# A change to a kernel

A Trainium2 kernel in raw Bass. Each change is traced through the code before it is run; then its result is given, and at the end why.

## The inputs

From the reference program:

~~~python
kernel_name = 'mk_conv_attn_hybrid_d2_conv_nhwc256_r2_813df9'
~~~

The reference program's inputs, by name, type and shape:

~~~text
x: float32 [2, 32, 32, 128]
L0_conv_qkv_w: float32 [128, 384]
L0_conv_qkv_b: float32 [384]
L0_conv_rpb: float32 [8, 13, 13]
L0_conv_proj_w: float32 [128, 128]
L0_conv_proj_b: float32 [128]
L0_conv_g1_w: float32 [128, 32]
L0_conv_g1_b: float32 [32]
L0_conv_g2_w: float32 [32, 1]
L0_conv_g2_b: float32 [1]
L0_conv_ln_g: float32 [128]
L0_conv_ln_b: float32 [128]
L1_attn_Wt: float32 [128, 32]
L1_attn_Wx: float32 [128, 32]
L1_attn_bh: float32 [32]
L1_attn_Wa: float32 [32, 1]
L1_attn_ba: float32 [1]
L1_ffn_gate_w: float32 [128, 8]
L1_ffn_gate_b: float32 [8]
L1_ffn_w1: float32 [8, 128, 512]
L1_ffn_b1: float32 [8, 512]
L1_ffn_w2: float32 [8, 512, 128]
L1_ffn_b2: float32 [8, 128]
~~~

## The kernel

This version passes the check below. Parts that the changes do not touch are left out, as marked.

~~~python
from contextlib import ExitStack
import numpy as np
import concourse.bass as bass
from concourse import mybir
F32 = mybir.dt.float32
I32 = mybir.dt.int32
U32 = mybir.dt.uint32
ALU = mybir.AluOpType
ACT = mybir.ActivationFunctionType
AX = mybir.AxisListType.X
P = 128
B, HT, WD, C = 2, 32, 32, 128
NT = B * HT * WD
L = HT * WD
ROWS = P // WD
NB = NT // P
BPI = NB // B
KW_ = 7
HALO = KW_ // 2
NH, HD = 8, 16
HP = 32
NG = 4
TOP, INNER, BOTTOM = range(3)
KEY_ROWS = (ROWS + 4, ROWS + 2 * HALO, ROWS + 4)
KEYS = tuple(rows * WD for rows in KEY_ROWS)
KMAX = KEYS[INNER]
CHUNKS = tuple(-(-k // P) for k in KEYS)
PW = CHUNKS[INNER] * P
# ... lines 29 to 35 stand in the diff
GH = C // 4
QPG = P // U
CH = 8
NE, FF = 8, 512
FC = FF // P
# ... lines 41 to 45 left out
HL = L // 2
BPH = BPI // 2
T = NB * CH
BIG = 1e30
FLT_MAX = float(np.finfo(np.float32).max)
SCALE = float(HD) ** -0.5
# ... lines 52 to 62 left out
def kind_of(j):
    return TOP if j % BPI == 0 else BOTTOM if j % BPI == BPI - 1 else INNER
# ... lines 65 to 71 left out
def chunks_before(rho):
    return sum(CHUNKS[kind_of(p // 2)] for p in range(rho))
# ... lines 74 to 81 left out
class Chain:
    def __init__(self, eng, sem):
        self.eng, self.sem, self.n = eng, sem, 0
    def __call__(self, instruction):
        self.n += 1
        instruction.then_inc(self.sem, 1)
        self.eng.wait_ge(self.sem, self.n)
    def end(self):
        self.eng.sem_clear(self.sem)
# ... lines 91 to 100 left out
def rsqrt_one(nc, link, y, half, w):
    link(nc.vector.tensor_scalar(w.bitcast(I32), half.bitcast(I32), 1, None, ALU.arith_shift_right))
    link(nc.vector.tensor_scalar(y.bitcast(I32), w.bitcast(I32), -1.0, float(0x5F3759DF - (1 << 22) - (1 << 31)), ALU.mult, ALU.add))
# ... lines 104 to 113 stand in the diff
        self.last = first + units - 1
GROUPS = []
# ... lines 116 to 122 left out
FINAL = {g.block: n for n, g in enumerate(GROUPS) if g.half != 0}
PEND = [GROUPS[FINAL[p]].last for p in range(NB)]
# ... lines 125 to 132 left out
def sums_at(t):
    img, keys_3 = T // 2, project_step(NB - 1) + 9
    gate = lambda u: -10 if u < 4 * BPH else KEYS_1 if u < img else KEYS_2 if u < img + 4 * BPH else keys_3
    return [u for u in range(T) if max(u - DEPTH + 1, gate(u)) == t]
def leasts_before(n):
    return n if GROUPS[n].half is None or (n and GROUPS[n - 1].half is None) else n - 1
# ... lines 139 to 154 stand in the diff
    return next((rho for rho in range(RS, NR) if step(rho) == t), None)
def block_at(t, step):
    return next((j for j in range(BS, NB) if step(j) == t), None)
def turn_at(t):
    return next(((rho, c) for rho in range(RS, NR) for c in range(CHUNKS[kind_of(rho // 2)])
                 if turn_step(rho, c) == t), None)
def query_block(t, phase):
    return next((p for p in range(NB) if PEND[p] + 1 + phase == t), None)
def group_end(t):
    return next((n for n, g in enumerate(GROUPS) if g.last + 1 == t), None)
# ... lines 165 to 180 stand in the diff
            return ctx.enter_context(nc.sbuf_tensor(name, shape, dt))
        def sem(name):
            return ctx.enter_context(nc.semaphore(name))
        cst = sb("cst", [P, CST_COLS])
        def c_(name, lo=0, hi=None):
            a, b = CST[name]
            return cst[:, a + lo:(a + hi if hi is not None else b)]
        xT = sb("xT", [P, NT])
        x_one = sb("x_one", [P, NB, C + 1])
        x_all = x_one[:, :, 0:C]
# ... lines 191 to 208 left out
        o += TILES * C
        high, low, fill, good = (front[:, o + i * 3 * C:o + (i + 1) * 3 * C].rearrange("p (n c) -> p n c", n=3)
# ... lines 211 to 224 stand in the diff
        w1 = back[:, 0:NE * FF].rearrange("p (e f) -> p e f", e=NE)
        w2 = back[:, NE * FF:2 * NE * FF].rearrange("p (e c d) -> p e c d", e=NE, c=FC)
        o = 2 * NE * FF
        b2w = back[:, o:o + TILES * C].rearrange("p (n c) -> p n c", n=TILES)
        o += TILES * C
# ... lines 230 to 236 stand in the diff
        gt = sb("gt", [P, NB])
        k4 = sb("k4", [P, NT])
        q4 = sb("q4", [P, B * L // QPG])
# ... lines 240 to 242 left out
        nmh = sb("nmh", [P, BPH])
        nml = sb("nml", [P, 1])
        nmin = sb("nmin", [P, 1])
# ... lines 246 to 271 left out
        ps = ctx.enter_context(nc.psum_tensor("ps", [P, 8 * 512], F32))
        def bank(i, lo=0, hi=512):
# ... lines 274 to 280 stand in the diff
        gz_done, gt_ready = sem("gz_done"), sem("gt_ready")
        s_done, n_ready, p_ready, pt_done = sem("s_done"), sem("n_ready"), sem("p_ready"), sem("pt_done")
        ptd_ready, pta_ready, pv_done = sem("ptd_ready"), sem("pta_ready"), sem("pv_done")
        ots_ready, z_done, rz_ready, zt_done = sem("ots_ready"), sem("z_done"), sem("rz_ready"), sem("zt_done")
        otn_ready, proj_done, y_ready = sem("otn_ready"), sem("proj_done"), sem("y_ready")
        pair_done = sem("pair_done")
        turn_done, turn_copied = sem("turn_done"), sem("turn_copied")
        sixth_done, sixth_read = sem("sixth_done"), sem("sixth_read")
        misc_done, misc_read, scratch_read = sem("misc_done"), sem("misc_read"), sem("scratch_read")
# ... lines 290 to 295 stand in the diff
        xn_ready, oh_ready, slot_ready = sem("xn_ready"), sem("oh_ready"), sem("slot_ready")
        blank_ready, blank_st, ld_b2 = sem("blank_ready"), sem("blank_st"), sem("ld_b2")
        t2_st = [sem(f"t2_st{i}") for i in range(2)]
        scattered = [sem(f"scattered{i}") for i in range(2)]
        ld_xe, ld_xr = [sem(f"ld_xe{i}") for i in range(4)], [sem(f"ld_xr{i}") for i in range(2)]
        xeT_done, xeT_ready = sem("xeT_done"), sem("xeT_ready")
        w1_done, h_out = sem("w1_done"), sem("h_out")
        w2_done, ye_ready, y_out = sem("w2_done"), sem("ye_ready"), sem("y_out")
# ... lines 304 to 312 stand in the diff
        def act_turned(rho, c):
            return chunks_before(rho) - rho + (1 if c == 0 else 2)
        def turn_bank(rho, c):
            return 4 + (chunks_before(rho) + c) % 2
        def probs_before(rho, c):
# ... lines 318 to 324 stand in the diff
        NEW_KEYS = [0, 4 * BPH, T // 2, T // 2 + 4 * BPH]
# ... lines 326 to 339 left out
        def _(sp):
# ... lines 341 to 362 stand in the diff
                    sp.dma_start(b2w, b2_d.rearrange("p (n c) -> p n c", n=TILES)).then_inc(ld_b2, 16)
                store(i)
            sp.wait_ge(h_used, T)
            for i in range(2):
                sp.wait_ge(scattered[i], 16 * NB // 2)
            def fetch(to, lo, hi, c0, c1, done):
                src = xbuf_d[lo * P:hi * P, c0:c1].rearrange("(n p) c -> p n c", p=P)
                sp.dma_start(to[:, lo:hi, :], src).then_inc(done, 16)
# ... lines 371 to 376 left out
            sp.wait_ge(out_st, 16 * TILES)
            for i in range(2):
                sp.wait_ge(t2_st[i], 16 * NB // 2)
        @block.gpsimd
        def _(pool):
# ... lines 382 to 418 left out
            def key_query_sums(u):
                g = GROUPS[GROUP_AT[u]]
                img, half = g.block // BPI, g.half
                if u >= DEPTH:
                    pool.wait_ge(h_used, u - DEPTH + 1)
                if u in NEW_KEYS:
                    pool.wait_ge(k4_ready, 1 + NEW_KEYS.index(u))
                    pool.wait_ge(q4_ready, 1 + NEW_KEYS.index(u))
# ... lines 427 to 433 left out
            def scatter(i):
# ... lines 435 to 437 left out
                nc.gpsimd.indirect_dma_start(xbuf_d, bass.IndirectOffsetOnAxis(ap=slots[i % 2][:, :], axis=0),
# ... lines 439 to 454 stand in the diff
                if t == middle + 5:
# ... lines 456 to 489 left out
        def _(pe):
# ... lines 491 to 530 left out
            def score_pair(rho, pair):
                pe.wait_ge(n_ready, NG * rho + 2 * pair)
# ... lines 533 to 535 left out
            def turn_probs(rho, c):
                j, r = divmod(rho, 2)
                if c == 0:
                    pe.wait_ge(p_ready, NG * (rho + 1))
                if c >= 2:
                    pe.wait_ge(pta_ready, act_turned(rho, 0))
                elif rho:
                    past = CHUNKS[kind_of((rho - 1) // 2)] - 2 + c
                    if past == 1:
                        pe.wait_ge(ptd_ready, rho)
                    else:
# ... lines 547 to 553 stand in the diff
                    pe.wait_ge(p_ready, NG * (rho + 1))
# ... lines 555 to 561 stand in the diff
                j, r = divmod(rho, 2)
                chunks = CHUNKS[kind_of(j)]
                for c in range(chunks):
                    for g in range(NG):
# ... lines 566 to 569 left out
            def values(rho):
                pe.wait_ge(ptd_ready, rho + 1)
                pe.wait_ge(pta_ready, act_turned(rho, 0 if CHUNKS[kind_of(rho // 2)] == 2 else 2))
# ... lines 573 to 589 left out
            def sums(j):
                pe.wait_ge(ots_ready, j + 1)
                if j:
                    pe.wait_ge(y_ready, j)
# ... lines 594 to 597 left out
            def misc_free(t):
                if misc_uses(t):
                    pe.wait_ge(misc_read, misc_uses(t))
                if scales_before(t):
                    pe.wait_ge(scratch_read, scales_before(t))
            def sums_late(t, j):
# ... lines 604 to 611 stand in the diff
                    last = nc.tensor.transpose(bank(7, (r + 1) * P, (r + 2) * P),
                                               rzx[j % 2][:, r * P:(r + 1) * P], c_("ident"))
# ... lines 614 to 617 left out
            def spread_late(t, j):
                pe.wait_ge(rz_ready, j + 1)
                misc_free(t)
                spread_sums(j).then_inc(misc_done, 1)
# ... lines 622 to 628 left out
                project_heads(j).then_inc(proj_done, 1)
# ... lines 630 to 635 stand in the diff
            pe.wait_ge(q_ready, 4)
# ... lines 637 to 647 left out
            for rho in range(RS):
# ... lines 649 to 653 left out
                    values(rho - 1)
# ... lines 655 to 685 stand in the diff
                if half == 0:
                    pe.wait_ge(h_ready, t + 1)
                    if t == 0:
                        pe.wait_ge(q4_ready, 1)
# ... lines 690 to 692 left out
                for at, _, keys, _, row, c in (tiles if keys_whole(t) else tiles[half * QPG:(half + 1) * QPG]):
                    to, at = (half, at + half * HL) if keys_whole(t) else (g.block % 2, at)
# ... lines 695 to 718 left out
                nc.tensor.transpose(bank(7, 3 * P, 4 * P), rec[p % 2][:, 0:C], c_("ident")).then_inc(misc_done, 1)
            def logits(t, p):
                misc_free(t)
                nc.tensor.matmul(bank(7, NH, NH + NE), xnT[:, :], c_("gate"), start=True, stop=True).then_inc(misc_done, 1)
            def counts(t, p):
# ... lines 724 to 727 left out
                nc.tensor.matmul(at, ones[:, :], osum[:, :], start=False, stop=True).then_inc(misc_done, 1)
            def keep_clock(n):
                for _ in range(n):
                    nc.tensor.matmul(bank(3, 0, P), c_("ident"), c_("tri"), start=True, stop=True)
            for t in range(begin(RS), END):
                rho = round_at(t, begin)
                if rho is not None:
                    if rho == RPI:
                        pe.wait_ge(q_ready, 8)
# ... lines 737 to 742 stand in the diff
                rho = round_at(t - 1, begin)
                if rho is not None:
                    score_pair(rho, 1)
                if t == begin(RS):
# ... lines 747 to 757 stand in the diff
                if t == ENTRY:
                    pe.wait_ge(n_ready, NG * RPI)
# ... lines 760 to 770 left out
                if t in ROWS_STEPS:
                    pe.wait_ge(turn_copied, turn_uses(t))
                    value_rows(3 + ROWS_STEPS.index(t), 4).then_inc(turn_done, 1)
# ... lines 774 to 779 left out
                j = block_at(t, project_step)
                if j is not None:
                    project_late(t, j)
                if t == KEYS_1:
# ... lines 784 to 791 stand in the diff
                if t == KEYS_2:
                    pe.wait_ge(n_ready, NG * NR)
                    key_half(2, 2)
                    query_columns(2, 3)
                if t == late_rows + 7:
                    pe.wait_ge(q4_ready, 3)
                    turn_tokens(3, 3)
                if t == late_rows + 8:
                    query_columns(3, 3)
# ... lines 801 to 818 stand in the diff
                    energies(t, 0)
                if turn_at(t):
                    turn_probs_late(*turn_at(t))
# ... lines 822 to 828 stand in the diff
            def turn_slots(q):
# ... lines 830 to 846 left out
            def second_product(e):
                pe.wait_ge(h_out, FC * (e + 1))
                for k, row, at, n in parts_of(e):
                    to = slot_bank(k)
# ... lines 851 to 868 left out
        def _(act):
            act.wait_ge(small_ready, 1)
            def query_rows(img, i, r, frm):
                act.wait_ge(q_done, 4 * img + 2 * i + r + 1)
                nc.scalar.activation(q_par[r][:, i * 512:(i + 1) * 512], bank(frm), ACT.Identity,
                                     bias=sbq[:, r:r + 1], scale=SCALE).then_inc(q_ready, 1)
            def soften(rho, gs):
                j, r = divmod(rho, 2)
# ... lines 877 to 883 stand in the diff
                if c == 0 and rho >= 2:
# ... lines 885 to 891 left out
            def tokens_out(half, frm):
                act.wait_ge(tT_done, half + 1)
                nc.scalar.activation(xT[:, half * 512:(half + 1) * 512], bank(frm), ACT.Copy).then_inc(tT_ready, 1)
            def keys_out(half, frm):
                act.wait_ge(k4_done, half + 1)
                nc.scalar.activation(k4[:, half * 512:(half + 1) * 512], bank(frm), ACT.Copy).then_inc(k4_ready, 1)
# ... lines 898 to 903 left out
            nc.scalar.activation(g1, bank(7), ACT.Relu, bias=c_("bg1")).then_inc(g1_ready, 1)
            for rho in range(RS):
                if rho >= 2 and rho % 2 == 0:
                    heads_out((rho - 2) // 2)
                if rho == 0:
                    act.wait_ge(gz_done, 1)
                    nc.scalar.activation(gt[:, :].rearrange("p (g k) -> p k g", g=NG),
                                         bank(7, 0, NB).rearrange("p (k g) -> p k g", g=NG), ACT.Tanh,
                                         bias=hg2b[:, :], scale=0.5).then_inc(gt_ready, 1)
# ... lines 913 to 923 stand in the diff
                nc.scalar.activation(ring[t % DEPTH], ring[t % DEPTH], ACT.Tanh).then_inc(h_ready, 1)
            def soften_main(p):
                act.wait_ge(least_ready, FINAL[p] + 1)
                lo = 0
                if GROUPS[FINAL[p]].half is not None:
                    lo = HL
                    nc.scalar.activation(pm[:, 0:HL], pmh[:, p % BPI, :], ACT.Exp, bias=nmin[:, :], scale=-1.0)
                nc.scalar.activation(pm[:, lo:L], pm[:, lo:L], ACT.Exp, bias=nmin[:, :], scale=-1.0).then_inc(pm_ready, 1)
# ... lines 932 to 952 stand in the diff
                    n, at = (3 - i) * P, (5 * q + 3 * i) * P
                    nc.scalar.activation(xeT[:, at:at + n], bank(4 + i, 0, n), ACT.Copy).then_inc(xeT_ready, 1)
            def rectified(e):
                if e >= 2:
                    act.wait_ge(w2_done, (e - 2) // 2 * 5 + (2 if e % 2 == 0 else 5))
                for c in range(FC):
                    act.wait_ge(w1_done, FC * e + c + 1)
                    nc.scalar.activation(h[e % 2][:, c, :], bank(c, 0, CAP), ACT.Relu,
                                         bias=c_("b1", e * FC + c, e * FC + c + 1)).then_inc(h_out, 1)
            def gate_exps(half):
                act.wait_ge(ld_xr[half], 16)
                nc.scalar.activation(lge[:, half * 10:(half + 1) * 10, :], xr[:, half * 10:(half + 1) * 10, C:C + NE],
                                     ACT.Exp).then_inc(ge_ready, 1)
# ... lines 966 to 976 left out
        def _(dve):
# ... lines 978 to 982 left out
            def key_rows(i, frm):
                dve.wait_ge(k_done, i + 1)
                at = i % 2 * 512
                nc.vector.tensor_scalar(kT[:, at:at + 512], bank(frm), c_("bk"), None, ALU.add).then_inc(k_ready, 1)
# ... lines 987 to 991 left out
            def value_rows(group, frm):
                img, n = divmod(4 * group, VB)
                return nc.vector.tensor_tensor(vals[:, n:n + 4, :, 0:HD],
                                               bank(frm).rearrange("p (n h d) -> p n h d", n=4, h=NH),
                                               c_("bv").rearrange("p (h d) -> p h d", h=NH)[:, None, :, :].broadcast_to(
                                                   [P, 4, NH, HD]), ALU.add).then_inc(v_ready, 1)
            def bias_score(rho, g, frm):
# ... lines 999 to 1012 stand in the diff
                    bias_score(rho, g, g)
            def bias_pair(rho, pair):
                dve.wait_ge(pair_done, 2 * (rho - RS) + pair + 1)
                for g in range(2 * pair, 2 * pair + 2):
                    bias_score(rho, g, 2 + g % 2)
            def turned(rho):
                dve.wait_ge(pt_done, chunks_before(rho) + 2)
# ... lines 1020 to 1022 left out
            def turned_late(rho, c):
                dve.wait_ge(turn_done, probs_before(rho, c) + 1)
                if rho < RS + 2:
                    dve.wait_ge(pv_done, rho - 1)
                else:
                    dve.wait_ge(sixth_done, sixth_writes(values_step(rho - 2)) + 1)
# ... lines 1029 to 1063 left out
            def gated_late(t, j):
                dve.wait_ge(misc_done, misc_uses(t + 1))
                gate_heads(j).then_inc(misc_read, 1)
            def heads_out_late(t, j):
                dve.wait_ge(sixth_done, sixth_writes(t + 1))
                nc.vector.tensor_copy(ots[j % 2][:, :], bank(6, 0, 2 * P)).then_inc(sixth_read, 1)
# ... lines 1070 to 1077 left out
            def scale(lo, hi, half, w):
                a = slice(lo, hi)
                link(nc.vector.tensor_scalar(half, mvs[:, a, 1], 1e-5, 0.5, ALU.add, ALU.mult))
                rsqrt_start(nc, link, lny[:, a], half, w)
# ... lines 1082 to 1088 stand in the diff
                for j in range(lo, hi):
                    last = nc.vector.tensor_scalar(to[:, j, :], y_all[:, j, :], mvs[:, j, 0:1], lny[:, j:j + 1],
# ... lines 1091 to 1093 left out
            def weigh_rows(lo, hi):
                rows = y_all[:, lo:hi, :]
                link(nc.vector.tensor_tensor(rows, rows, c_("lng")[:, None, :].broadcast_to([P, hi - lo, C]), ALU.mult))
                link(nc.vector.tensor_tensor(rows, rows, c_("lnb")[:, None, :].broadcast_to([P, hi - lo, C]), ALU.add))
                link.end()
            key_rows(0, 2)
# ... lines 1100 to 1106 stand in the diff
            dve.wait_ge(v_done, 3)
            value_rows(2, 6)
            nc.vector.memset(ones[:, :], 1.0)
            for rho in range(RS):
# ... lines 1111 to 1117 stand in the diff
                    link(nc.vector.tensor_scalar(gate[:, :], gt[:, :], 0.5, 0.5, ALU.mult, ALU.add))
                    dve.wait_ge(ld_rest, 16)
                    link(nc.vector.tensor_scalar(osum[:, :], c_("limit"), 0.5 + CAP, 1.0 / P, ALU.subtract, ALU.mult))
# ... lines 1121 to 1129 left out
                if rho == 8:
                    dve.wait_ge(y_ready, 3)
                    row_stats(0, 3)
                if rho == 9:
                    dve.wait_ge(y_ready, 4)
# ... lines 1135 to 1145 left out
            def key_query_sums(u):
                g = GROUPS[GROUP_AT[u]]
                img, half = g.block // BPI, g.half
                if u >= DEPTH:
                    dve.wait_ge(h_used, u - DEPTH + 1)
# ... lines 1151 to 1156 stand in the diff
                if half == 1 and img == 0:
                    base -= HL
# ... lines 1159 to 1164 left out
            def least(n):
# ... lines 1166 to 1168 left out
                if g.half == 0:
# ... lines 1170 to 1172 left out
                    nc.vector.tensor_tensor_reduce(out=pmh[:, k, :], in0=bank(p % 2), in1=c_("ba").broadcast_to([P, HL]),
                                                   scale=-1.0, scalar=3e38, op0=ALU.add, op1=ALU.min,
                                                   accum_out=nmh[:, k:k + 1]).then_inc(least_ready, 1)
                    return
                if p:
                    dve.wait_ge(turn_done, main_before(p - 1, 1) + 1)
                if g.half == 1:
# ... lines 1180 to 1186 stand in the diff
                nc.vector.tensor_tensor_reduce(out=pm[:, :], in0=ps[:, 0:L], in1=c_("ba").broadcast_to([P, L]),
                                               scale=-1.0, scalar=3e38, op0=ALU.add, op1=ALU.min,
                                               accum_out=nmin[:, :]).then_inc(least_ready, 1)
# ... lines 1190 to 1196 stand in the diff
                r = rec[p % 2]
                dve.wait_ge(sixth_done, sixth_writes(t + 1))
# ... lines 1199 to 1206 left out
                dve.sem_inc(sixth_read, 1)
# ... lines 1208 to 1233 left out
            def slotted(t, p):
                cum, oha, past = (bank(7, at, at + NE) for at in (NH + NE, 72, 80))
# ... lines 1236 to 1245 left out
                dve.sem_inc(misc_read, 1)
                link.end()
            def tokens_out(half, frm):
                dve.wait_ge(tT_done, half + 1)
                nc.vector.tensor_copy(xT[:, half * 512:(half + 1) * 512], bank(frm)).then_inc(tT_ready, 1)
            def keys_out(half, frm):
                dve.wait_ge(k4_done, half + 1)
                nc.vector.tensor_copy(k4[:, half * 512:(half + 1) * 512], bank(frm)).then_inc(k4_ready, 1)
            for t in range(begin(RS), END):
# ... lines 1255 to 1268 stand in the diff
                    keys_out(2, 2)
                    dve.wait_ge(q4_done, 3)
                    nc.vector.tensor_scalar(q4[:, 2 * P:3 * P], bank(3, 0, P), c_("bh"), None, ALU.add).then_inc(q4_ready, 1)
                if t == late_rows + 7:
                    tokens_out(3, 3)
                if t == late_rows + 8:
                    dve.wait_ge(q4_done, 4)
                    nc.vector.tensor_scalar(q4[:, 3 * P:4 * P], bank(3, 0, P), c_("bh"), None, ALU.add).then_inc(q4_ready, 1)
                if t == late_rows + 9:
                    keys_out(3, 3)
                if group_end(t) is not None:
                    least(group_end(t))
                for u in sums_at(t):
# ... lines 1282 to 1289 stand in the diff
                    bias_pair(rho, 1)
                if t == begin(RS):
                    inverse(BS - 1)
                if t == begin(RS) + 1:
# ... lines 1294 to 1305 left out
                if t in ROWS_STEPS:
                    dve.wait_ge(turn_done, turn_uses(t) + 1)
                    dve.wait_ge(sixth_done, sixth_writes(values_step(RPI - 1) + 1))
                    value_rows(3 + ROWS_STEPS.index(t), 4)
                    dve.wait_ge(v_ready, 4 + ROWS_STEPS.index(t))
# ... lines 1311 to 1319 left out
                    scaled_late(t, j)
# ... lines 1321 to 1348 stand in the diff
                    dve.sem_inc(ln_last, 1)
                    link.end()
                if t == project_step(7) + 1:
                    dve.wait_ge(misc_read, misc_uses(t))
# ... lines 1353 to 1356 left out
                if t == project_step(7) + 2:
# ... lines 1358 to 1362 left out
                    dve.sem_inc(t_ready[1], 1)
# ... lines 1364 to 1425 left out
def _layouts(i):
# ... lines 1427 to 1444 left out
    parts = {
# ... lines 1446 to 1453 left out
        "bh": col(np.tile(a["L1_attn_bh"], QPG)), "ba": rows(a["L1_attn_ba"]),
# ... lines 1455 to 1461 left out
    for j in (0, 1, BPI - 1):
        kind, r0 = kind_of(j), ROWS * j
        k0 = first_key(j) // WD
        table = np.full((ROWS, WD, NH, KEY_ROWS[kind], WD), -BIG, f)
# ... lines 1466 to 1492 left out
~~~

## The check

Each version is built for the chip and then run in the instruction-level simulator with its race detector on. The run must end, and the outputs must be finite and agree with the reference within bounds. A version can fail by a data race, a semaphore race, a deadlock, NaN or inf, wrong values, a read of memory that it has not written, or a refusal by the build. The simulator fills memory that was never written with NaN and refuses most reads of bytes that still belong to an earlier tile.

## Change 1, to the kernel above

~~~diff
--- before.py
+++ after.py
@@ -29,7 +29,7 @@
 VB = 12
 NR = 2 * NB
 RPI = NR // B
-RS = 12
+RS = 14
 BS = RS // 2
 U = 32
 DEPTH = 4
@@ -104,10 +104,11 @@
     for _ in range(3):
         link(nc.vector.tensor_scalar(w, y, y, half, ALU.mult, ALU.mult))
         link(nc.vector.tensor_scalar(y, w, 1.5, y, ALU.subtract, ALU.mult))
-BEGIN = dict(zip(range(RS, NR), [-6, -3, 0, 3] + [8 + 4 * k for k in range(8)] + [39 + 3 * k for k in range(8)]))
-ROWS_STEPS = (8, 9, 10)
-ENTRY = 5
-KEYS_1, TOKENS_2, KEYS_2 = 14, 59, 62
+BEGIN = dict(zip(range(RS, NR), [-5, -3] + [4 + 4 * k for k in range(8)] + [36 + 3 * k for k in range(8)]))
+ROWS_STEPS = (4, 5, 6)
+ENTRY = 1
+NORM_1 = 0
+KEYS_1, TOKENS_2, KEYS_2 = 10, 56, 59
 class Group:
     def __init__(self, block, half, first, units):
         self.block, self.half, self.first, self.units = block, half, first, units
@@ -139,16 +140,16 @@
 def begin(rho):
     return BEGIN[rho]
 def turn_step(rho, c):
-    return begin(rho) + 3 + c
+    return begin(rho) + 4 + c
 def values_step(rho):
-    return begin(rho) + 3 + CHUNKS[kind_of(rho // 2)]
+    return begin(rho) + 4 + CHUNKS[kind_of(rho // 2)]
 def sums_step(j):
     return values_step(2 * j + 1) + 1
 def spread_step(j):
     return values_step(2 * j + 1) + 2
 def project_step(j):
     t = values_step(2 * j + 1) + 3
-    while t - 7 in PEND:
+    while t - 8 in PEND:
         t += 1
     return t
 def round_at(t, step):
@@ -165,16 +166,16 @@
 def turn_uses(t):
     n = sum(r < t for r in ROWS_STEPS)
     n += sum(turn_step(rho, c) < t for rho in range(RS, NR) for c in range(CHUNKS[kind_of(rho // 2)]))
-    return n + sum(PEND[p] + 2 + half < t for p in range(NB) for half in range(2))
+    return n + sum(PEND[p] + 3 + half < t for p in range(NB) for half in range(2))
 def sixth_writes(t):
     n = sum(values_step(rho) < t for rho in range(RS, NR))
-    return n + sum(PEND[p] + 5 < t for p in range(NB))
+    return n + sum(PEND[p] + 6 < t for p in range(NB))
 def sixth_reads(t):
     n = sum(values_step(2 * j + 1) < t for j in range(BS, NB))
-    return n + sum(PEND[p] + 5 < t for p in range(NB))
+    return n + sum(PEND[p] + 6 < t for p in range(NB))
 def misc_uses(t):
     n = sum((sums_step(j) < t) + (spread_step(j) < t) + (project_step(j) < t) for j in range(BS, NB))
-    return n + sum(PEND[p] + 1 + k < t for p in range(NB) for k in (6, 7, 8))
+    return n + sum(PEND[p] + 1 + k < t for p in range(NB) for k in (7, 8, 9))
 def program(nc, cst_d, xT_d, x_d, top_d, inner_d, bottom_d, w1_d, w2_d, b2_d, xbuf_d, out_d):
     with ExitStack() as ctx:
         def sb(name, shape, dt=F32):
@@ -211,14 +212,15 @@
                                  for i in range(4))
         good = good.bitcast(U32)
         assert o + 12 * C <= DEPTH * QPG * L
-        back = sb("back", [P, NH * sum(KEYS) + 4 * NG * PW])
+        back = sb("back", [P, NH * (KEYS[TOP] + KEYS[INNER]) + 5 * NG * PW])
         o, btab = 0, []
-        for k in KEYS:
+        for k in KEYS[:2]:
             btab.append(back[:, o:o + NH * k].rearrange("p (h k) -> p h k", h=NH))
             o += NH * k
+        btab.append(btab[TOP])
         prob = [back[:, o + i * NG * PW:o + (i + 1) * NG * PW].rearrange("p (g k) -> p g k", g=NG)
-                for i in range(2)]
-        o += 2 * NG * PW
+                for i in range(3)]
+        o += 3 * NG * PW
         pts = [back[:, o + i * NG * PW:o + (i + 1) * NG * PW].rearrange("p (c k) -> p c k", c=PW // P)
                for i in range(2)]
         size = o + 2 * NG * PW
@@ -230,7 +232,7 @@
         assert o <= size
         ots = [sb(f"ots{i}", [P, 2 * P]) for i in range(2)]
         otn = [sb(f"otn{i}", [P, 2 * P]) for i in range(2)]
-        mn = [sb(f"mn{i}", [P, NG]) for i in range(2)]
+        mn = [sb(f"mn{i}", [P, NG]) for i in range(3)]
         rzx = [sb(f"rzx{i}", [P, NH * HP]) for i in range(2)]
         sbq = sb("sbq", [P, 2])
         hg2b = sb("hg2b", [P, 1])
@@ -274,7 +276,7 @@
             return ps[:, 512 * i + lo:512 * i + hi]
         ld_cst, ld_rest, ld_x, ld_w = sem("ld_cst"), sem("ld_rest"), sem("ld_x"), sem("ld_w")
         ld_xT = [sem(f"ld_xT{i}") for i in range(4)]
-        ld_tab = [sem(f"ld_tab{i}") for i in range(3)]
+        ld_edge, ld_inner = sem("ld_edge"), sem("ld_inner")
         small_ready, pads_ready = sem("small_ready"), sem("pads_ready")
         q_done, k_done, v_done, g1_done = sem("q_done"), sem("k_done"), sem("v_done"), sem("g1_done")
         q_ready, k_ready, v_ready, g1_ready = sem("q_ready"), sem("k_ready"), sem("v_ready"), sem("g1_ready")
@@ -290,6 +292,7 @@
         ln_scale, ln_rows, ln_last = sem("ln_scale"), sem("ln_rows"), sem("ln_last")
         t_ready = [sem(f"t_ready{i}") for i in range(4)]
         tT_done, tT_ready = sem("tT_done"), sem("tT_ready")
+        k5_done = sem("k5_done")
         k4_done, k4_ready, q4_done, q4_ready = sem("k4_done"), sem("k4_ready"), sem("q4_done"), sem("q4_ready")
         pool_sums, dve_sums, h_ready, h_used = sem("pool_sums"), sem("dve_sums"), sem("h_ready"), sem("h_used")
         least_ready, pm_ready = sem("least_ready"), sem("pm_ready")
@@ -304,9 +307,9 @@
         ge_ready, prb_ready, b2w_ready, dest_ready = sem("ge_ready"), sem("prb_ready"), sem("b2w_ready"), sem("dest_ready")
         out_st = sem("out_st")
         dve_chain, pool_chain = sem("dve_chain"), sem("pool_chain")
-        END = T + 12
+        END = T + 13
         middle, late_rows = project_step(11), project_step(NB - 1)
-        SCALES = (project_step(6) + 1, project_step(6) + 3, project_step(7) + 1, project_step(7) + 2,
+        SCALES = (NORM_1, NORM_1 + 3, project_step(7) + 1, project_step(7) + 2,
                   middle + 2, middle + 8, late_rows + 1, late_rows + 4)
         def scales_before(t):
             return sum(a < t for a in SCALES)
@@ -318,7 +321,7 @@
             t = turn_step(rho, c)
             return turn_uses(t) + (t in ROWS_STEPS)
         def main_before(p, half):
-            t = PEND[p] + 2 + half
+            t = PEND[p] + 3 + half
             return turn_uses(t) + (t in ROWS_STEPS) + (1 if turn_at(t) else 0)
         def keys_whole(u):
             return GROUPS[GROUP_AT[u]].half is None
@@ -341,22 +344,24 @@
             sp.dma_start(cst[:, 0:CST_FIRST], cst_d[:, 0:CST_FIRST]).then_inc(ld_cst, 16)
             for i in range(2):
                 sp.dma_start(xT[:, i * 512:(i + 1) * 512], xT_d[:, i * 512:(i + 1) * 512]).then_inc(ld_xT[i], 16)
-            sp.dma_start(btab[TOP].rearrange("p h k -> p (h k)"), top_d).then_inc(ld_tab[TOP], 16)
+            sp.dma_start(btab[TOP].rearrange("p h k -> p (h k)"), top_d).then_inc(ld_edge, 16)
             for i in range(2, 4):
                 sp.dma_start(xT[:, i * 512:(i + 1) * 512], xT_d[:, i * 512:(i + 1) * 512]).then_inc(ld_xT[i], 16)
-            sp.dma_start(btab[INNER].rearrange("p h k -> p (h k)"), inner_d).then_inc(ld_tab[INNER], 16)
+            sp.dma_start(btab[INNER].rearrange("p h k -> p (h k)"), inner_d).then_inc(ld_inner, 16)
             sp.dma_start(cst[:, CST_FIRST:CST_COLS], cst_d[:, CST_FIRST:CST_COLS]).then_inc(ld_rest, 16)
             sp.dma_start(x_all[:, :, :], x_d.rearrange("(n p) c -> p n c", p=P)).then_inc(ld_x, 16)
-            sp.dma_start(btab[BOTTOM].rearrange("p h k -> p (h k)"), bottom_d).then_inc(ld_tab[BOTTOM], 16)
             sp.wait_ge(blank_ready, 1)
             sp.dma_start(xbuf_d.rearrange("(n p) c -> p n c", p=P),
                          rec[0][:, None, :].broadcast_to([P, TILES, REC])).then_inc(blank_st, 16)
+            for past, table in ((2, bottom_d), (RPI, top_d), (RPI + 2, bottom_d)):
+                sp.wait_ge(n_ready, NG * past)
+                sp.dma_start(btab[TOP].rearrange("p h k -> p (h k)"), table).then_inc(ld_edge, 16)
             def store(i):
-                sp.wait_ge(sixth_read, sixth_reads(PEND[i] + 6))
+                sp.wait_ge(sixth_read, sixth_reads(PEND[i] + 7))
                 sp.dma_start(out_d[i * P:(i + 1) * P, :], rec[i % 2][:, C:2 * C]).then_inc(t2_st[i % 2], 16)
             past = values_step(NR - 1)
             for i in range(NB):
-                if PEND[i] + 5 > past and (i == 0 or PEND[i - 1] + 5 <= past):
+                if PEND[i] + 6 > past and (i == 0 or PEND[i - 1] + 6 <= past):
                     sp.wait_ge(sixth_done, sixth_writes(past + 1))
                     sp.dma_start(w1, w1_d.rearrange("p (e f) -> p e f", e=NE)).then_inc(ld_w, 16)
                     sp.dma_start(w2, w2_d.rearrange("p (e c d) -> p e c d", e=NE, c=FC)).then_inc(ld_w, 16)
@@ -439,16 +444,16 @@
                                              rec[i % 2][:, :], None, bounds_check=NE * CAP - 1,
                                              oob_is_err=False).then_inc(scattered[i % 2], 16)
             for t in range(begin(RS), END):
-                p = query_block(t, 10)
+                p = query_block(t, 11)
                 if p is not None:
                     scatter(p)
                 for u in sums_at(t):
                     key_query_sums(u)
-                if t == project_step(6) + 2:
+                if t == NORM_1 + 1:
                     scale_rows(2, 4, 7)
                     weigh_rows("lng", ALU.mult, 4, 7)
                     weigh_rows("lnb", ALU.add, 4, 7, done=True)
-                if t == project_step(6) + 4:
+                if t == NORM_1 + 4:
                     normal_rows(2, 4, 7)
                 if t == middle + 4:
                     scale_rows(3, 8, 12)
@@ -547,7 +552,7 @@
                         pe.wait_ge(pta_ready, act_turned(rho - 1, past))
                 for g in range(NG):
                     last = nc.tensor.transpose(bank(turn_bank(rho, c), g * P, (g + 1) * P),
-                                               prob[r][:, g, c * P:(c + 1) * P], c_("ident"))
+                                               prob[rho % 3][:, g, c * P:(c + 1) * P], c_("ident"))
                 last.then_inc(pt_done, 1)
             def turn_probs_late(rho, c):
                 if c == 0:
@@ -555,7 +560,7 @@
                 if probs_before(rho, c):
                     pe.wait_ge(turn_copied, probs_before(rho, c))
                 for g in range(NG):
-                    last = nc.tensor.transpose(bank(4, g * P, (g + 1) * P), prob[rho % 2][:, g, c * P:(c + 1) * P],
+                    last = nc.tensor.transpose(bank(4, g * P, (g + 1) * P), prob[rho % 3][:, g, c * P:(c + 1) * P],
                                                c_("ident"))
                 last.then_inc(turn_done, 1)
             def value_products(rho):
@@ -604,8 +609,7 @@
                 pe.wait_ge(sixth_read, sixth_reads(values_step(2 * j + 1)) + 1)
                 if j == BS:
                     pe.wait_ge(y_ready, BS)
-                else:
-                    misc_free(t)
+                misc_free(t)
                 head_sums(j).then_inc(misc_done, 1)
             def spread_sums(j):
                 for r in range(2):
@@ -630,6 +634,22 @@
             def project_late(t, j):
                 misc_free(t)
                 project_heads(j).then_inc(misc_done, 1)
+            def turn_tokens(half, to):
+                pe.wait_ge(t_ready[half], 2 if half == 1 else 1)
+                for k in range(4):
+                    last = nc.tensor.transpose(bank(to, k * P, (k + 1) * P), x_all[:, 4 * half + k, :], c_("ident"))
+                last.then_inc(tT_done, 1)
+            def key_half(half, to):
+                pe.wait_ge(tT_ready, half + 1)
+                nc.tensor.matmul(bank(to), c_("wx4"), xT[:, half * 512:(half + 1) * 512],
+                                 start=True, stop=True).then_inc(k4_done, 1)
+            def query_columns(half, to):
+                pe.wait_ge(tT_ready, half + 1)
+                by4 = xT[:, half * HL:(half + 1) * HL].rearrange("p (m g) -> p g m", g=QPG)
+                for g in range(QPG):
+                    last = nc.tensor.matmul(bank(to, 0, P)[g * U:(g + 1) * U, :], c_("wt"), by4[:, g, :],
+                                            start=True, stop=True)
+                last.then_inc(q4_done, 1)
             project_in(0, (0, 1, 2))
             project_in(1, (3, 4, 5))
             value_rows(0, 6).then_inc(v_done, 1)
@@ -655,31 +675,19 @@
                 turn_probs(rho, 0)
                 if rho >= 2 and rho % 2 == 0:
                     sums((rho - 2) // 2)
+                if rho == RS - 1:
+                    pe.wait_ge(n_ready, NG * RS)
+                    turn_tokens(0, 0)
                 turn_probs(rho, 1)
                 if rho >= 2 and rho % 2 == 0:
                     spread((rho - 2) // 2)
                 if CHUNKS[kind_of(rho // 2)] > 2:
                     turn_probs(rho, 2)
-            def turn_tokens(half, to):
-                pe.wait_ge(t_ready[half], 2 if half == 1 else 1)
-                for k in range(4):
-                    last = nc.tensor.transpose(bank(to, k * P, (k + 1) * P), x_all[:, 4 * half + k, :], c_("ident"))
-                last.then_inc(tT_done, 1)
-            def key_half(half, to):
-                pe.wait_ge(tT_ready, half + 1)
-                nc.tensor.matmul(bank(to), c_("wx4"), xT[:, half * 512:(half + 1) * 512],
-                                 start=True, stop=True).then_inc(k4_done, 1)
-            def query_columns(half, to):
-                pe.wait_ge(tT_ready, half + 1)
-                by4 = xT[:, half * HL:(half + 1) * HL].rearrange("p (m g) -> p g m", g=QPG)
-                for g in range(QPG):
-                    last = nc.tensor.matmul(bank(to, 0, P)[g * U:(g + 1) * U, :], c_("wt"), by4[:, g, :],
-                                            start=True, stop=True)
-                last.then_inc(q4_done, 1)
-            pe.wait_ge(n_ready, NG * RS)
             values(RS - 1)
+            query_columns(0, 1)
             pe.wait_ge(ptd_ready, RS)
             pe.wait_ge(pta_ready, chunks_before(RS) - RS)
+            key_half(0, 5)
             def energies(t, half):
                 n = GROUP_AT[t]
                 g = GROUPS[n]
@@ -737,6 +745,7 @@
                         pe.wait_ge(k_ready, 4)
                     if rho == RPI + 2:
                         pe.wait_ge(q4_ready, 2)
+                        pe.wait_ge(k4_ready, 2)
                     if rho == NR - 1:
                         pe.wait_ge(tT_ready, 3)
                     score_pair(rho, 0)
@@ -747,11 +756,8 @@
                     sums(BS - 1)
                 if t == begin(RS) + 1:
                     spread(BS - 1)
-                    turn_tokens(0, 0)
                 if t == begin(RS) + 2:
                     project(BS - 1)
-                    key_half(0, 5)
-                    query_columns(0, 1)
                 rho = round_at(t, values_step)
                 if rho is not None:
                     values_late(t, rho)
@@ -784,8 +790,10 @@
                     pe.wait_ge(n_ready, NG * (RPI + 2))
                     turn_tokens(1, 2)
                     query_columns(1, 3)
+                    key_half(1, 2)
+                if t == NEW_KEYS[1] - DEPTH + 1:
                     pe.wait_ge(dve_sums, NEW_KEYS[1])
-                    key_half(1, 5)
+                    nc.tensor.matmul(bank(5), c_("wx4"), xT[:, 512:1024], start=True, stop=True).then_inc(k5_done, 1)
                 if t == TOKENS_2:
                     pe.wait_ge(n_ready, NG * (NR - 1))
                     turn_tokens(2, 3)
@@ -801,18 +809,18 @@
                 if t == late_rows + 9:
                     pe.wait_ge(q4_ready, 4)
                     key_half(3, 3)
-                p = query_block(t, 4)
+                p = query_block(t, 5)
                 if p is not None:
                     attend(t, p)
                     if p == NB - 1:
                         keep_clock(10)
-                p = query_block(t, 6)
+                p = query_block(t, 7)
                 if p is not None:
                     turn_normed(t, p)
-                p = query_block(t, 7)
+                p = query_block(t, 8)
                 if p is not None:
                     logits(t, p)
-                p = query_block(t, 8)
+                p = query_block(t, 9)
                 if p is not None:
                     counts(t, p)
                 if 0 <= t < T:
@@ -822,7 +830,7 @@
                 if 0 <= t < T:
                     energies(t, 1)
                 for half in range(2):
-                    p = query_block(t, 1 + half)
+                    p = query_block(t, 2 + half)
                     if p is not None:
                         turn_main(p, half)
             keep_clock(28)
@@ -877,7 +885,8 @@
                 n = KEYS[kind_of(j)]
                 for g in gs:
                     act.wait_ge(n_ready, NG * rho + g + 1)
-                    nc.scalar.activation(prob[r][:, g, 0:n], prob[r][:, g, 0:n], ACT.Exp, bias=mn[r][:, g:g + 1],
+                    p = prob[rho % 3][:, g, 0:n]
+                    nc.scalar.activation(p, p, ACT.Exp, bias=mn[rho % 3][:, g:g + 1],
                                          scale=-1.0).then_inc(p_ready, 1)
             def turned(rho, c):
                 act.wait_ge(pt_done, chunks_before(rho) + c + 1)
@@ -913,11 +922,16 @@
                 if rho + 1 < RS:
                     soften(rho + 1, (0, 1))
                 turned(rho, 0)
+                if rho == RS - 1:
+                    tokens_out(0, 0)
                 if rho + 1 < RS:
                     soften(rho + 1, (2, 3))
                 if CHUNKS[kind_of(rho // 2)] > 2:
                     turned(rho, 2)
             heads_out(BS - 1)
+            act.wait_ge(q4_done, 1)
+            nc.scalar.activation(q4[:, 0:P], bank(1, 0, P), ACT.Identity, bias=c_("bh")).then_inc(q4_ready, 1)
+            keys_out(0, 5)
             def hidden_units(t):
                 act.wait_ge(pool_sums, t + 1)
                 act.wait_ge(dve_sums, t + 1)
@@ -932,21 +946,15 @@
             for t in range(begin(RS), END):
                 if 0 <= t < T:
                     hidden_units(t)
-                p = query_block(t, 1)
+                p = query_block(t, 2)
                 if p is not None:
                     soften_main(p)
-                rho = round_at(t - 1, begin)
+                rho = round_at(t - 2, begin)
                 if rho is not None:
                     soften(rho, (0, 1))
-                rho = round_at(t - 2, begin)
+                rho = round_at(t - 3, begin)
                 if rho is not None:
                     soften(rho, (2, 3))
-                if t == begin(RS) + 1:
-                    tokens_out(0, 0)
-                if t == begin(RS) + 2:
-                    keys_out(0, 5)
-                    act.wait_ge(q4_done, 1)
-                    nc.scalar.activation(q4[:, 0:P], bank(1, 0, P), ACT.Identity, bias=c_("bh")).then_inc(q4_ready, 1)
             def turned_slots(q):
                 for i in range(2):
                     act.wait_ge(xeT_done, 2 * q + i + 1)
@@ -999,14 +1007,14 @@
                 j, r = divmod(rho, 2)
                 kind = kind_of(j)
                 n = KEYS[kind]
-                if g == 0 and 2 <= rho < RS + 2:
-                    dve.wait_ge(pt_done, chunks_before(rho - 1))
-                if g == 0 and rho >= RS + 2:
-                    dve.wait_ge(turn_done, probs_before(rho - 2, CHUNKS[kind_of((rho - 2) // 2)] - 1) + 1)
-                nc.vector.tensor_tensor_reduce(out=prob[r][:, g, 0:n], in0=bank(frm, 0, n),
+                if g == 0 and 3 <= rho < RS + 3:
+                    dve.wait_ge(pt_done, chunks_before(rho - 2))
+                if g == 0 and rho >= RS + 3:
+                    dve.wait_ge(turn_done, probs_before(rho - 3, CHUNKS[kind_of((rho - 3) // 2)] - 1) + 1)
+                nc.vector.tensor_tensor_reduce(out=prob[rho % 3][:, g, 0:n], in0=bank(frm, 0, n),
                                                in1=btab[kind][:, 2 * g + r, :], scale=-1.0, scalar=3e38,
                                                op0=ALU.add, op1=ALU.min,
-                                               accum_out=mn[r][:, g:g + 1]).then_inc(n_ready, 1)
+                                               accum_out=mn[rho % 3][:, g:g + 1]).then_inc(n_ready, 1)
             def bias_scores(rho):
                 dve.wait_ge(s_done, rho + 1)
                 for g in range(NG):
@@ -1082,7 +1090,8 @@
                 for _ in range(2):
                     rsqrt_turn(nc, link, lny[:, a], half, w)
             def scale_late(t, lo, hi):
-                dve.wait_ge(misc_done, misc_uses(t + 1))
+                if misc_uses(t + 1):
+                    dve.wait_ge(misc_done, misc_uses(t + 1))
                 scale(lo, hi, bank(7, 32, 32 + hi - lo), bank(7, 48, 48 + hi - lo))
                 dve.sem_inc(scratch_read, 1)
             def normal_rows(to, lo, hi):
@@ -1100,7 +1109,7 @@
             key_rows(1, 5)
             dve.wait_ge(v_done, 1)
             value_rows(0, 6)
-            dve.wait_ge(ld_tab[TOP], 16)
+            dve.wait_ge(ld_edge, 16)
             bias_scores(0)
             dve.wait_ge(v_done, 2)
             value_rows(1, 7)
@@ -1111,7 +1120,7 @@
                 j = (rho - 2) // 2
                 if rho + 1 < RS:
                     if rho == 1:
-                        dve.wait_ge(ld_tab[INNER], 16)
+                        dve.wait_ge(ld_inner, 16)
                     bias_scores(rho + 1)
                 if rho == 2:
                     dve.wait_ge(gt_ready, 1)
@@ -1151,6 +1160,8 @@
                 if u in NEW_KEYS:
                     dve.wait_ge(k4_ready, 1 + NEW_KEYS.index(u))
                     dve.wait_ge(q4_ready, 1 + NEW_KEYS.index(u))
+                if u == NEW_KEYS[1]:
+                    dve.wait_ge(k5_done, 1)
                 base = 5 * 512 if img == 0 else 2 * 512
                 if half is None and img == 0:
                     base -= HL
@@ -1180,7 +1191,7 @@
                     link(nc.vector.tensor_tensor_reduce(out=pm[:, HL:L], in0=bank(p % 2), in1=c_("ba").broadcast_to([P, HL]),
                                                         scale=-1.0, scalar=3e38, op0=ALU.add, op1=ALU.min,
                                                         accum_out=nml[:, :]))
-                    nc.vector.tensor_tensor(nmin[:, :], nml[:, :], nmh[:, p % BPI:p % BPI + 1],
+                    nc.vector.tensor_scalar(nmin[:, :], nml[:, :], nmh[:, p % BPI:p % BPI + 1], None,
                                             ALU.min).then_inc(least_ready, 1)
                     link.end()
                     return
@@ -1190,7 +1201,7 @@
             def turned_main(p, half):
                 dve.wait_ge(turn_done, main_before(p, half) + 1)
                 if p and half == 0:
-                    dve.wait_ge(sixth_done, sixth_writes(PEND[p - 1] + 6))
+                    dve.wait_ge(sixth_done, sixth_writes(PEND[p - 1] + 7))
                 nc.vector.tensor_copy(ptm[:, 4 * half:4 * half + 4, :].rearrange("p k q -> p (k q)"),
                                       bank(4)).then_inc(turn_copied, 1)
             def attended(t, p):
@@ -1255,14 +1266,14 @@
                 if turn_at(t - 1):
                     turned_late(*turn_at(t - 1))
                 for half in range(2):
-                    p = query_block(t - 1, 1 + half)
+                    p = query_block(t - 1, 2 + half)
                     if p is not None:
                         turned_main(p, half)
                 if t == KEYS_1:
                     tokens_out(1, 2)
                     dve.wait_ge(q4_done, 2)
                     nc.vector.tensor_scalar(q4[:, P:2 * P], bank(3, 0, P), c_("bh"), None, ALU.add).then_inc(q4_ready, 1)
-                    keys_out(1, 5)
+                    keys_out(1, 2)
                 if t == TOKENS_2:
                     tokens_out(2, 3)
                 if t == KEYS_2:
@@ -1282,8 +1293,8 @@
                     key_query_sums(u)
                 rho = round_at(t, begin)
                 if rho is not None:
-                    if rho == RPI - 2:
-                        dve.wait_ge(ld_tab[BOTTOM], 16)
+                    if rho in (RPI - 2, RPI, NR - 2):
+                        dve.wait_ge(ld_edge, 16 * (2 + (RPI - 2, RPI, NR - 2).index(rho)))
                     bias_pair(rho, 0)
                 rho = round_at(t - 1, begin)
                 if rho is not None:
@@ -1321,28 +1332,28 @@
                 j = block_at(t, project_step)
                 if j is not None:
                     gated_late(t, j)
-                p = query_block(t, 4)
+                p = query_block(t, 5)
                 if p is not None:
                     attended(t, p)
-                p = query_block(t, 5)
+                p = query_block(t, 6)
                 if p is not None:
                     normed(p)
-                p = query_block(t, 6)
+                p = query_block(t, 7)
                 if p is not None:
                     turned_normed(t)
-                p = query_block(t, 7)
+                p = query_block(t, 8)
                 if p is not None:
                     route(t, p)
-                p = query_block(t, 8)
+                p = query_block(t, 9)
                 if p is not None:
                     slotted(t, p)
-                if t == project_step(6) + 1:
-                    dve.wait_ge(misc_read, misc_uses(t))
+                if t == NORM_1:
+                    dve.wait_ge(y_ready, BS)
                     row_stats(4, 7)
                     scale_late(t, 4, 7)
                     dve.sem_inc(ln_scale, 1)
                     link.end()
-                if t == project_step(6) + 3:
+                if t == NORM_1 + 3:
                     dve.wait_ge(ln_rows, 2)
                     row_stats(4, 7)
                     scale_late(t, 4, 7)
~~~

### Trace

1. The diff, in order.
- RS goes 12→14, so BS=7. BEGIN, ROWS_STEPS, ENTRY and the KEYS/TOKENS steps move earlier, and NORM_1=0 is new.
- turn_step and values_step gain one step. The PEND offsets gain one in turn_uses, the sixth counts and misc_uses.
- btab[BOTTOM] aliases btab[TOP]. `prob` and `mn` have three buffers.
- ld_tab becomes ld_edge and ld_inner. k5_done is new. END, SCALES and main_before move.
- SP loads the edge table four times. Pool uses NORM_1 and scatters at phase 11.
- PE reads prob[rho % 3], sums_late always calls misc_free, tokens/queries/keys of half 0 move before the late loop, and keys of half 1 go to bank 2 and later to bank 5.
- ACT softens one step later and gains tokens_out, q4 and keys_out before its late loop.
- DVE changes its prob waits, scale_late's wait, the nmin operation, the k5_done wait, the edge waits and the phases.

2. BEGIN. NB=16, NR=32, RPI=16. range(14,32) has 18 entries and the list has 2+8+8=18. rho14:-5, rho15:-3, rho16..23: 4..32, rho24..31: 36..57. Turn steps: rho14 -1,0; rho15 1,2; rho16 8,9; rho31 61,62. Spacing 3 with three chunks gives 4,5,6 then 7,8,9, so there is no overlap. ROWS_STEPS 4,5,6 hold no turn, and values_step(15)=3 precedes the overwrite of vals, which also waits on `sixth_writes(values_step(RPI-1) + 1)`.

3. `back`. CHUNKS are 2,3,2, KEYS 256,320,256, PW 384. The size is 8·576+5·1536=12288 floats. Tables 4608, three probs 4608, two pts 3072: exactly 12288. w1+w2 take 8192, and b2w, at 20 tiles, 2560: 10752, so the assert holds. The total shrinks by 512 floats.

4. Can the shared edge table be overwritten early? SP waits n_ready 8 (rho 0,1 biased), then loads bottom. rho 14 waits ld_edge 16·2=32. SP waits 64 (rho 0..15 done) and loads top; rho 16 waits 48. SP waits 72 (rho 17 done) and loads bottom; rho 30 waits 64. Each load is issued only after a DVE wait has seen the previous one complete, so no count mixes two DMAs in flight. Does the blocked SP starve anyone? n_ready 72 comes at t=9, before any store is needed.

5. Three prob buffers. For 3≤rho<17 the wait is `chunks_before(rho - 2)`, every chunk of rho-3; rho 16 names rho 13, still in the early loop. rho 17 waits on turn_done for rho 14's last chunk (t=0) while it begins at t=8. A late middle round, rho 27 at t=45, waits for rho 24's last turn at 42. mn[rho%3] is covered too, since the transposes wait for p_ready after Exp read it.

6. Is prob[2]'s tail 320:384 written? turn_probs chunk 2 reads columns 256:384 of inner rounds. The pad writes behind pads_ready are in left-out lines; whether they walk `prob` is not printed. No printed line shows a fault.

7. Tokens of half 0 at rho=13. PE waits `n_ready, NG * RS`=56, so banks 0..3 have been read; turn_tokens writes bank 0. ACT's tokens_out follows turned(13,0), whose transposes precede turn_tokens on PE. turn_probs(13,1) needs act_turned(12,2), issued in ACT's round 12, so there is no cycle there. t_ready[0] must come before DVE's turned(13), which waits for turn_probs(13,1). Its lines are left out, but the earlier loop ended at rho 11, and rows 0..3 start at rho 8 and 9.

8. query_columns(0,1) waits tT_ready 1. key_half(0,5) follows ptd_ready 14 and all pta copies, so bank 5's transposes have been read. ACT, after heads_out(6), reads banks 1 and 5. DVE's u=0 (t=-3) waits k4_ready 1 and q4_ready 1, so its bank 5 reads do not meet ACT's. Energies wait q4_ready 1.

9. NORM_1. DVE at t=0 waits y_ready 7; project(6) is issued at t=-3, so this arrives, and bank 7 is quiet. misc_uses(1)=0, because sums_step(7)=4, so the skipped wait has nothing to cover. At t=3 misc_uses(4)=0 as well. PE's next bank 7 write is sums_late at t=4, and its added `misc_free(t)` waits scratch_read scales_before(4)=2. That closes the collision which the Trainium skill's PSUM page would otherwise report as an error.

10. Can DVE at t=3 and Pool lock up? DVE waits ln_rows 2. Pool reaches it at t=1 after u=4, needing h_used 1 from energies(0). Those need dve_sums 1 (t=-3) and DVE's copies at t=0, all before DVE's wait. Pool's normal_rows at t=4 follows DVE's t=3.

11. KEYS_1=10. t_ready[1]=2 needs row 7: project_step(7)=6, so t=8. PE waits n_ready 72, writes tokens to bank 2 and queries to bank 3. key_half(1,2) rewrites bank 2 after tT_ready 2, that is after DVE's copy. rho 18 (t=12) waits q4_ready 2 and the new k4_ready 2, so banks 2 and 3 are free.

12. Bank 5 refill. t=16-4+1=13: PE waits dve_sums 16 (u=15 at t=12), then writes bank 5 and increments k5_done. DVE's u=16 falls at max(13,10)=13 and waits k5_done 1. PE's earlier work at t=13, score_pair(18,1), needs only bias_pair(18,0) from t=12. No cycle. GpSimd cannot read PSUM, so its keys come from k4, which k4_ready 2 covers.

13. Image 1. TOKENS_2=56 waits n_ready 124; rho 30 is biased at 54, 55. rho 31 at 57 waits tT_ready 3. KEYS_2=59 follows rho 31's pair at 58; u=64 falls at 61. project_step(15) is about 66, so keys_3 is about 75, below u=80's step 77.

14. Phases. attend at phase 5 = PEND+6, matching sixth_writes. turn_normed/logits/counts at 7,8,9 = PEND+8,9,10, matching misc_uses. turn_main at PEND+3,+4 matches turn_uses. `t - 8 in PEND` tracks turn_normed. Two misc uses in one step would both be complete before DVE reads, since gated_late waits misc_uses(t+1); the other readers' waits are partly left out. The last scatter, at most 127+12=139, is below END=141.

15. nmin: tensor_scalar with nml as tensor and nmh as an fp32 [P,1] pointer scalar, min, second op None. This is legal, and link() has waited for nml, which covers DVE's earlier write of nmh too.

16. Weighing. No printed line gives a race, a cycle or a wrong index. The unseen points are the pad of the third prob buffer and the place of t_ready[0]. The riskiest new access is the PE rewrite of bank 5 at t=13, closed by `pe.wait_ge(dve_sums, NEW_KEYS[1])` and `dve.wait_ge(k5_done, 1)`. The forecast is a pass, with an uninitialised read of prob[2]'s tail as the chief remaining risk.

Verdict before the run: it passes the check (chance of passing: 77 in 100).

### Result

The version passed the check. It also gave the right result on a Trainium2 chip.

## Why change 1 passed

A near version failed with a data race:

~~~text
PsumBankConflict: PSUM bank conflict (core 0): DVE WRITE(ps) and the earlier PE WRITE(ps) both use PSUM bank 7, partitions 0-31, and nothing orders them: the earlier instruction is PE instruction #539 and engine DVE is only synchronized with PE instructions through #523.
Prior Instruction I-1787 :  PE Matmult out=[dt.float32@ps_set+3588:[[4096, 128], [1, 4]]] in=[dt.float32@cst_set+1065:[[1759, 128], [1, 4]], dt.float32@ots1_set+128:[[256, 128], [1, 128]]] start_tensor_calc=True stop_tensor_calc=True tile_size=(128, 128) tile_position=(0, 0)  update:S[misc_done]++1
[cut]
~~~

From that version to this one:

~~~diff
--- before.py
+++ after.py
@@ -293,4 +293,5 @@
         t_ready = [sem(f"t_ready{i}") for i in range(4)]
         tT_done, tT_ready = sem("tT_done"), sem("tT_ready")
+        k5_done = sem("k5_done")
         k4_done, k4_ready, q4_done, q4_ready = sem("k4_done"), sem("k4_ready"), sem("q4_done"), sem("q4_ready")
         pool_sums, dve_sums, h_ready, h_used = sem("pool_sums"), sem("dve_sums"), sem("h_ready"), sem("h_used")
@@ -609,6 +610,5 @@
                 if j == BS:
                     pe.wait_ge(y_ready, BS)
-                else:
-                    misc_free(t)
+                misc_free(t)
                 head_sums(j).then_inc(misc_done, 1)
             def spread_sums(j):
@@ -746,4 +746,5 @@
                     if rho == RPI + 2:
                         pe.wait_ge(q4_ready, 2)
+                        pe.wait_ge(k4_ready, 2)
                     if rho == NR - 1:
                         pe.wait_ge(tT_ready, 3)
@@ -790,6 +791,8 @@
                     turn_tokens(1, 2)
                     query_columns(1, 3)
+                    key_half(1, 2)
+                if t == NEW_KEYS[1] - DEPTH + 1:
                     pe.wait_ge(dve_sums, NEW_KEYS[1])
-                    key_half(1, 5)
+                    nc.tensor.matmul(bank(5), c_("wx4"), xT[:, 512:1024], start=True, stop=True).then_inc(k5_done, 1)
                 if t == TOKENS_2:
                     pe.wait_ge(n_ready, NG * (NR - 1))
@@ -1158,4 +1161,6 @@
                     dve.wait_ge(k4_ready, 1 + NEW_KEYS.index(u))
                     dve.wait_ge(q4_ready, 1 + NEW_KEYS.index(u))
+                if u == NEW_KEYS[1]:
+                    dve.wait_ge(k5_done, 1)
                 base = 5 * 512 if img == 0 else 2 * 512
                 if half is None and img == 0:
@@ -1269,5 +1274,5 @@
                     dve.wait_ge(q4_done, 2)
                     nc.vector.tensor_scalar(q4[:, P:2 * P], bank(3, 0, P), c_("bh"), None, ALU.add).then_inc(q4_ready, 1)
-                    keys_out(1, 5)
+                    keys_out(1, 2)
                 if t == TOKENS_2:
                     tokens_out(2, 3)
~~~

The easiest place to break is PSUM bank 7 around t=3 and t=4. `NORM_1` moves the DVE row scaling to t=0 and t=3. It uses `bank(7, 32, 32 + hi - lo)` as scratch, and its wait on PE is skipped because `misc_uses` is 0 there. PE writes bank 7 at `sums_step(7)` = 4, for j=7=BS. With the `else` removed, `misc_free(t)` now runs for that block too: `scales_before(4)` is 2, so PE waits `scratch_read` 2, which DVE raises only after the scaling's chained instructions.

The near version kept the `else`, so block 7 skipped that wait. Its message names the PE Matmult with `ots1` (7 is odd), output `ps_set+3588` = 7·512+4, incrementing `misc_done`: `head_sums(7)`. The DVE instruction is cut; the repair points to the t=3 scaling, since `misc_uses(4)` is 0 and the added call therefore gives block 7 only the `scratch_read` wait, while the other lines that differ concern the keys in banks 2 and 5. PE's other waits do not cover the scaling: DVE itself has already seen `y_ready` 7 at t=0, and `sixth_read` is met by the DVE copy of the heads, likely issued earlier in that step (the call's place is left out).

The deciding rule is the PSUM page's: two engines may not touch one bank and quadrant unordered, even at different columns. The message reports the same. Before the change BS was 6 and the first scaling stood at `project_step(6) + 1`, after block 6's sums.

The trace in hindsight. The forecast was right. Step 9 decided it: it found the skipped DVE wait, `misc_uses(4)=0`, and closed the collision with the added `misc_free(t)` waiting for `scratch_read` 2. Step 16 named the bank 5 refill as the riskiest access; the near run broke in bank 7, which step 9 had already closed.

Steps 6 and 7 rested on left-out lines: the pad columns of the third prob buffer and the place of `t_ready[0]`. Steps 9, 10 and 14 also leaned on unprinted increments or waits (`y_ready`, `ln_rows`, the other readers of bank 7). The simulator pass settles these doubts for the simulator; the chip's right result is reported separately.

To carry over. When a step that uses PSUM scratch is moved earlier, recompute each wait count at the new step, and check that special cases such as the first block still wait for the scratch to be released before another engine writes that bank.
